# A change to a kernel

A Trainium2 kernel in Tile for eight cores. Each change is traced through the code before it is run; then its result is given, and at the end why.

## The inputs

From the reference program:

~~~python
kernel_name = 'mk_adaln_d1_jaxref_r4_969ac7'
_drawn_inputs = setup_float32
def setup_float32(seed: int=0):
    np.random.seed(seed)
    _w = jnp.asarray
    def _L0_attn_setup():
        import jax, jax.numpy as jnp
        import numpy as np
        HIDDEN = 512
        NUM_HEADS = 16
        HEAD_DIM = HIDDEN // NUM_HEADS
        RANK = 64
        BATCH = 1
        SEQ = 512
        key = jax.random.key(0)
        k1, k2, k3, k4, k5 = jax.random.split(key, 5)
        s_in = 0.02
        return {'hidden_states': jax.random.normal(k1, (BATCH, SEQ, HIDDEN), jnp.float32), 'Wq': jax.random.normal(k2, (RANK, HIDDEN), jnp.float32) * s_in, 'Wk': jax.random.normal(k3, (RANK, HIDDEN), jnp.float32) * s_in, 'Wv': jax.random.normal(k4, (HIDDEN, HIDDEN), jnp.float32) * s_in, 'Wo': jax.random.normal(k5, (HIDDEN, HIDDEN), jnp.float32) * s_in}
    _L0_attn_in = _L0_attn_setup()
    def _L0_ffn_setup():
        import math
        import jax, jax.numpy as jnp
        import numpy as np
        DIM = 512
        RANK = 8
        B, T = (4, 1024)
        def _orthogonal(key, n):
            a = jax.random.normal(key, (n, n), dtype=jnp.float32)
            q, r = jnp.linalg.qr(a)
            q = q * jnp.sign(jnp.diagonal(r))[None, :]
            return q
        key = jax.random.key(0)
        kx, kf = jax.random.split(key)
        x = jax.random.normal(kx, (B, T, DIM), dtype=jnp.float32)
        fkeys = jax.random.split(kf, RANK)
        factors = jnp.stack([_orthogonal(fkeys[r], DIM) * (r + 1) ** (-0.5) for r in range(RANK)])
        bias = jnp.zeros((DIM,), dtype=jnp.float32)
        return {'x': x, 'factors': factors, 'bias': bias}
    _L0_ffn_in = _L0_ffn_setup()
    _L0_c = _w((lambda *s: np.random.randn(*s).astype(np.float32) * 0.05)(4, 512))
    _L0_wmod = _w((lambda *s: np.random.randn(*s).astype(np.float32) * 0.05)(512, 6 * 512) * 512 ** (-0.5))
    _d = {'L0_attn_hidden_states': _L0_attn_in['hidden_states'], 'L0_attn_Wq': _L0_attn_in['Wq'], 'L0_attn_Wk': _L0_attn_in['Wk'], 'L0_attn_Wv': _L0_attn_in['Wv'], 'L0_attn_Wo': _L0_attn_in['Wo'], 'L0_ffn_factors': _L0_ffn_in['factors'], 'L0_ffn_bias': _L0_ffn_in['bias'], 'L0_c': _L0_c, 'L0_wmod': _L0_wmod}
    _x0 = _d['L0_attn_hidden_states']
    _d['L0_attn_hidden_states'] = jax.random.normal(jax.random.fold_in(jax.random.key(0), 1), (4, 1024, 512), dtype=_x0.dtype)
    del _x0
    return _d
def setup_float32(seed=0):
    import zlib
    import numpy as np
    out = dict(_drawn_inputs(seed))
    spreads = {'L0_ffn_bias': (0.0, 0.877)}
    factors = {'L0_attn_Wq': 7.96, 'L0_attn_Wk': 7.449, 'L0_attn_Wv': 7.243, 'L0_attn_Wo': 7.234}
    for name, (base, spread) in spreads.items():
        noise = np.random.default_rng([zlib.crc32(name.encode()), seed]).standard_normal(out[name].shape)
        drawn = base * np.exp(spread * noise) if base else spread * noise
        out[name] = jnp.asarray(drawn.astype(out[name].dtype))
    for name, factor in factors.items():
        out[name] = (out[name] * factor).astype(out[name].dtype)
    return out
def setup_inputs():
    return {k: jnp.asarray(v).astype(jnp.bfloat16) for k, v in setup_float32(0).items()}
~~~

## The kernel

This version passes the check below.

~~~python
from concourse import bass, mybir
from concourse.libnrt import (
    PhysicalAddress,
    get_dma_mask_from_physical,
    logical_to_physical_core_id,
)
from concourse.kernels.custom_comms.operand import DstId, remote_transfer
from concourse.masks import make_identity
F32 = mybir.dt.float32
BF16 = mybir.dt.bfloat16
F16 = mybir.dt.float16
ALU = mybir.AluOpType
ACTF = mybir.ActivationFunctionType
ET = mybir.EngineType
AX = mybir.AxisListType
P = 128
D = 512
EPS = 1e-5
MAX_SCALE = 64.0
def input_shard_spec():
    cores = ("core_a", "core_b", "hbm")
    return {
        "L0_attn_hidden_states": (("core_a", "core_b"), "hbm", None),
        "L0_attn_Wo": (("core_b", "hbm"), None),
        "L0_ffn_factors": (None, ("core_b", "hbm"), None),
        "L0_wmod": (None, cores),
    }
class Route:
    def __init__(self, arm):
        self.arm = arm
        self.rank = arm.logical % 8
        self.first = arm.logical - self.rank
    def phys(self, rank):
        return logical_to_physical_core_id(self.first + rank, self.arm.node_id_4)
    def mask(self, rank):
        return get_dma_mask_from_physical(self.arm.pa.phys, self.phys(rank))
    def mask_between(self, src, dst):
        return get_dma_mask_from_physical(self.phys(src), self.phys(dst))
    def dst(self, rank):
        pa = PhysicalAddress.from_phys(self.phys(rank))
        return DstId(rid=pa.rid, pnc=pa.pnc)
    def die_masks(self):
        first = self.rank - self.rank % 4
        taken, res = 0, {}
        for k in sorted(
            range(first, first + 4), key=lambda k: (bin(self.mask(k)).count("1"), k)
        ):
            free = self.mask(k) & ~taken
            mine = [e for e in range(16) if free >> e & 1][:4]
            assert len(mine) == 4
            res[k] = sum(1 << e for e in mine)
            taken |= res[k]
        return res
def arms(tc, engines):
    for arm in tc.SwitchCoreId(engines, n=256):
        yield Route(arm)
def kernel(tc, ins, outs):
    nc = tc.nc
    with (
        tc.sbuf_pool(name="const", bufs=1) as cp,
        tc.sbuf_pool(name="work", bufs=2) as wp,
        tc.psum_pool(name="ps", bufs=1) as pp,
        tc.manual_schedule(
            engines={ET.PE, ET.Activation, ET.DVE, ET.Pool, ET.SP}
        ),
    ):
        build(tc, nc, ins, outs[0], cp, wp, pp)
def build(tc, nc, ins, out, cp, wp, pp):
    def ps(tag, shape, dt, name):
        return pp.tile(shape, dt, name=name, tag=tag)
    def sb(shape, dt, name):
        return cp.tile(shape, dt, name=name)
    c_sb = sb([4, D], BF16, "c_sb")
    x_sb = sb([P, 4, D], BF16, "x_sb")
    wm_sb = sb([P, 4, 384], BF16, "wm_sb")
    wqk_sb = sb([P, D], BF16, "wqk_sb")
    wo_sb = sb([P, D], BF16, "wo_sb")
    wv_sb = sb([P, 4, D], BF16, "wv_sb")
    f_sb = sb([P, 8, D], BF16, "f_sb")
    bias_sb = sb([P, D], BF16, "bias_sb")
    x_in = ins["L0_attn_hidden_states"]
    nc.scalar.dma_start(out=c_sb[:], in_=ins["L0_c"][:, :])
    nc.sync.dma_start(out=x_sb[:, 0, :], in_=x_in[0, 0:P, :])
    nc.sync.dma_start(
        out=wm_sb[:], in_=ins["L0_wmod"][:, :].rearrange("(t p) c -> p t c", p=P)
    )
    for t in range(1, 4):
        nc.sync.dma_start(out=x_sb[:, t, :], in_=x_in[0, t * P : (t + 1) * P, :])
    nc.sync.dma_start(out=wqk_sb[0:64, :], in_=ins["L0_attn_Wq"][:, :])
    nc.sync.dma_start(out=wqk_sb[64:128, :], in_=ins["L0_attn_Wk"][:, :])
    nc.sync.dma_start(out=wo_sb[:], in_=ins["L0_attn_Wo"][:, :])
    for h in range(2):
        nc.sync.dma_start(
            out=wv_sb[:, :, h * 256 : (h + 1) * 256],
            in_=ins["L0_attn_Wv"][:, h * 256 : (h + 1) * 256].rearrange("(t p) d -> p t d", p=P),
        )
    id_b = sb([P, P], BF16, "id_b")
    id_h = sb([P, P], F16, "id_h")
    ones_row = sb([1, P], F16, "ones_row")
    ones_col = sb([P, 1], BF16, "ones_col")
    ones_sq = sb([P, P], BF16, "ones_sq")
    mhalf = sb([P, 4], F32, "mhalf")
    wake = sb([1, 1], F32, "wake")
    make_identity(nc, id_b[:])
    nc.vector.memset(wake[:], 0.0)
    nc.vector.memset(ones_row[:], 1.0)
    nc.vector.memset(ones_col[:], 1.0)
    nc.vector.memset(mhalf[:], -0.5)
    nc.vector.memset(ones_sq[:], 1.0)
    nc.scalar.activation(wake[:], wake[:], ACTF.Exp)
    nc.vector.tensor_copy(id_h[:], id_b[:])
    zeros = sb([P, D], BF16, "zeros")
    nc.vector.memset(zeros[:], 0.0)
    def spin(n):
        for _ in range(n):
            nc.tensor.matmul(idle_ps[:], lhsT=id_b[:], rhs=zeros[:], start=True, stop=True)
    def load_factors(lo, hi):
        nc.vector.memset(f_sb[0:1, lo:hi, 0:1], 0.0)
        for g in range(lo, hi, 2):
            nc.sync.dma_start(
                out=f_sb[:, g : g + 2, :],
                in_=ins["L0_ffn_factors"][g : g + 2, :, :].rearrange("r d e -> d r e"),
            )
    mrow = sb([1, 3072], F16, "mrow")
    grow = sb([8, 384], BF16, "grow")
    wvo = sb([P, 4, 4, P], BF16, "wvo")
    fsum = sb([P, 4, D], BF16, "fsum")
    ka = [sb([65, D], F16, f"ka{h}") for h in range(2)]
    vp = [sb([P, 4, D], BF16, f"vp{h}") for h in range(2)]
    recv = sb([P, 8, 4, D], BF16, "recv")
    qa = sb([65, D], F16, "qa")
    kb = sb([P, D], F16, "kb")
    q2 = sb([P, D], F16, "q2")
    for h in range(2):
        nc.vector.memset(ka[h][64:65, :], MAX_SCALE)
    idle_ps = ps("x", [P, D], F32, "idle_ps")
    shared = [mrow, grow, wvo, fsum, ka[1], kb, vp[1], recv]
    with tc.collective(
        replica_groups=[list(range(8))], shared_outs=[s[:] for s in shared], sems=18
    ) as cc:
        s_mod, s_g, s_wvo, s_f, s_k = cc.sems[0:5]
        s_v = cc.sems[5:8]
        s_o = cc.sems[8:17]
        s_l = cc.sems[17]
        spin(3)
        ct_ps = ps("r", [P, 4, 4], BF16, "ct_ps")
        for t in range(4):
            nc.tensor.transpose(
                ct_ps[:, t, :], c_sb[:, t * P : (t + 1) * P], id_b[0:4, 0:4]
            )
        ce = sb([P, 4, 4], F32, "ce")
        sct = sb([P, 4, 4, 2], BF16, "sct")
        nc.scalar.activation(ce[:], ct_ps[:], ACTF.Exp, scale=-1.0)
        st = sb([P, 4, 6], F32, "st")
        ag = sb([P, 4, 2], F32, "ag")
        rstd = sb([P, 4], F32, "rstd")
        ve = sb([P, 4], F32, "ve")
        xn = sb([P, 4, D], F16, "xn")
        xt = sb([P, 4, D], F16, "xt")
        def stats(t):
            nc.vector.bn_stats(st[:, t, :], x_sb[:, t, :])
            nc.vector.bn_aggr(ag[:, t, :], st[:, t, :])
        def rsq(sl):
            nc.vector.tensor_scalar_add(ve[:, sl], ag[:, sl, 1], EPS)
            nc.gpsimd.tensor_tensor(
                out=rstd[:, sl], in0=ve[:, sl], in1=mhalf[:, sl], op=ALU.pow
            )
        def norm(t):
            nc.vector.tensor_scalar(
                out=xn[:, t, :], in0=x_sb[:, t, :], scalar1=ag[:, t, 0:1],
                scalar2=rstd[:, t : t + 1], op0=ALU.subtract, op1=ALU.mult,
            )
        def xpose(t, tag, eng):
            tp = ps(tag, [P, 4, P], F16, f"tp{t}")
            for dt in range(4):
                nc.tensor.transpose(tp[:, dt, :], xn[:, t, dt * P : (dt + 1) * P], id_h[:])
            o = xt[:, :, t * P : (t + 1) * P]
            if eng is nc.scalar:
                nc.scalar.copy(o, tp[:])
            else:
                nc.vector.tensor_copy(o, tp[:])
        stats(0)
        nc.vector.tensor_scalar_add(ce[:], ce[:], 1.0)
        nc.vector.reciprocal(ce[:], ce[:])
        for k in range(2):
            nc.vector.tensor_tensor(out=sct[:, :, :, k], in0=ct_ps[:], in1=ce[:], op=ALU.mult)
        spin(2)
        m_ps = ps("y", [8, 384], F32, "m_ps")
        for t in range(4):
            nc.tensor.matmul(
                m_ps[:], lhsT=sct[:, t, :, :].rearrange("p b k -> p (b k)"),
                rhs=wm_sb[:, t, :], start=t == 0, stop=t == 3,
            )
        spin(2)
        nc.vector.bn_stats(st[:, 1, :], x_sb[:, 1, :])
        nc.vector.bn_stats(st[:, 2, :], x_sb[:, 2, :])
        nc.vector.bn_aggr(ag[:, 1, :], st[:, 1, :])
        rsq(slice(0, 2))
        load_factors(0, 8)
        nc.vector.bn_stats(st[:, 3, :], x_sb[:, 3, :])
        nc.vector.bn_aggr(ag[:, 2, :], st[:, 2, :])
        mv = sb([8, 384], F16, "mv")
        mg = sb([8, 384], BF16, "mg")
        nc.scalar.copy(mv[:], m_ps[:])
        nc.scalar.copy(mg[:], m_ps[:])
        for src, dst, sem, to in (
            (mv, mrow, s_mod, "R S c -> S () (R c)"), (mg, grow, s_g, "R S c -> S R c")
        ):
            inc = cc.remote_dma_broadcast_einops(
                dst[:], src[:], remote_sem=sem, rearrange=to
            )
            cc.wait_inc(sem, inc, acquire=[dst[:]])
        nc.vector.bn_aggr(ag[:, 3, :], st[:, 3, :])
        rsq(slice(2, 4))
        wot = sb([P, 4, P], BF16, "wot")
        wot_ps = ps("s", [P, 4, P], BF16, "wot_ps")
        for ft in range(4):
            nc.tensor.transpose(wot_ps[:, ft, :], wo_sb[:, ft * P : (ft + 1) * P], id_b[:])
        nc.scalar.copy(wot[:], wot_ps[:])
        wqkt = sb([P, 4, P], BF16, "wqkt")
        wq_ps = ps("r", [P, 4, P], BF16, "wq_ps")
        for t in range(4):
            nc.tensor.transpose(wq_ps[:, t, :], wqk_sb[:, t * P : (t + 1) * P], id_b[:])
        nc.scalar.copy(wqkt[:], wq_ps[:])
        norm(0)
        norm(1)
        wvo_ps = ps("y", [P, 4, P], F32, "wvo_ps")
        def fuse(dts):
            for dt in dts:
                for ft in range(4):
                    nc.tensor.matmul(
                        wvo_ps[:, dt, :], lhsT=wv_sb[:, ft, dt * P : (dt + 1) * P],
                        rhs=wot[:, ft, :], start=ft == 0, stop=ft == 3,
                    )
        one = ones_row[0:1, 0:1]
        mc_ps = ps("r", [P, 4, 4], F32, "mc_ps")
        def columns(k, ch, row, unit):
            for t in range(4):
                o = ch * D + t * P
                nc.tensor.matmul(
                    mc_ps[:, k, t : t + 1], lhsT=row[0:1, o : o + P], rhs=unit,
                    start=True, stop=True,
                )
        fuse((0, 1))
        xpose(0, "t", nc.scalar)
        norm(2)
        norm(3)
        xpose(1, "o", nc.scalar)
        columns(0, 1, mrow, one)
        columns(1, 0, mrow, one)
        fuse((2, 3))
        mcol = sb([P, 4, 4], F32, "mcol")
        msh = sb([P, 4], F16, "msh")
        nc.vector.tensor_scalar_add(mcol[:, 0, :], mc_ps[:, 0, :], 1.0)
        nc.vector.tensor_copy(msh[:], mc_ps[:, 1, :])
        nc.vector.tensor_copy(mcol[:, 1, :], mc_ps[:, 1, :])
        wvo_my = sb([P, 4, P], BF16, "wvo_my")
        nc.scalar.copy(wvo_my[:], wvo_ps[:])
        def send(pairs):
            for rt in arms(tc, [ET.Pool]):
                for to, src, dst, sem in pairs:
                    if to == "die":
                        masks = rt.die_masks()
                    else:
                        masks = {rt.rank ^ 1: rt.mask(rt.rank ^ 1)}
                    cc.remote_dma_fused(
                        [
                            remote_transfer(
                                dst_ids=[rt.dst(k)], dma_engine_mask=masks[k],
                                remote_sem=sem.sem, src=src, dst=dst(rt),
                            )
                            for k in masks
                        ]
                    )
        send([("die", wvo_my[:], lambda rt: wvo[:, rt.rank % 4, :, :], s_wvo)])
        cc.wait_inc(s_wvo, 16, acquire=[wvo[:]])
        wqm = sb([P, 4, P], F16, "wqm")
        for t in range(4):
            nc.vector.tensor_scalar(
                out=wqm[:, t, :], in0=wqkt[:, t, :], scalar1=mcol[:, 0, t : t + 1],
                scalar2=None, op0=ALU.mult,
            )
        qb_ps = ps("s", [P, 1], F32, "qb_ps")
        for t in range(4):
            nc.tensor.matmul(
                qb_ps[:], lhsT=wqkt[:, t, :], rhs=msh[:, t : t + 1], start=t == 0, stop=t == 3
            )
        qb = sb([P, 1], F32, "qb")
        nc.vector.tensor_copy(qb[:], qb_ps[:])
        xpose(2, "x", nc.vector)
        xpose(3, "t", nc.scalar)
        gs = sb([8, 384], BF16, "gs")
        ga = sb([8, 384], BF16, "ga")
        qk_ps = [ps(tag, [P, 256], F32, f"qk_ps{tag}") for tag in ("o", "y")]
        def queries(h):
            for dt in range(4):
                nc.tensor.matmul(
                    qk_ps[h][:], lhsT=wqm[:, dt, :], rhs=xt[:, dt, h * 256 : (h + 1) * 256],
                    start=dt == 0, stop=dt == 3,
                )
        queries(0)
        columns(2, 4, mrow, one)
        columns(3, 3, mrow, one)
        queries(1)
        ht = sb([P, 4, D], F16, "ht")
        def mod(dt):
            nc.vector.tensor_scalar(
                out=ht[:, dt, :], in0=xt[:, dt, :], scalar1=mcol[:, 0, dt : dt + 1],
                scalar2=mcol[:, 1, dt : dt + 1], op0=ALU.mult, op1=ALU.add,
            )
        g_bc = [sb([P, D], BF16, f"g_bc{k}") for k in range(2)]
        def evac_act(dst, lo, h, to=0):
            nc.scalar.activation(
                dst[to : to + 64, h * 256 : (h + 1) * 256], qk_ps[h][lo : lo + 64, :], ACTF.Identity,
                bias=qb[lo : lo + 64, :],
            )
        def evac_dve(dst, lo, h):
            nc.vector.tensor_scalar(
                out=dst[0:64, h * 256 : (h + 1) * 256], in0=qk_ps[h][lo : lo + 64, :],
                scalar1=qb[lo : lo + 64, :], scalar2=None, op0=ALU.add,
            )
        def mod_act(dt):
            nc.scalar.activation(
                ht[:, dt, :], xt[:, dt, :], ACTF.Identity, bias=mcol[:, 1, dt : dt + 1],
                scale=mcol[:, 0, dt : dt + 1],
            )
        evac_act(ka[0], 64, 0)
        nc.vector.tensor_scalar(
            out=gs[:], in0=grow[:], scalar1=0.0, scalar2=-0.5, op0=ALU.is_ge, op1=ALU.add
        )
        nc.vector.tensor_tensor(out=ga[:], in0=grow[:], in1=gs[:], op=ALU.mult)
        nc.vector.tensor_scalar(
            out=ga[:], in0=ga[:], scalar1=0.125, scalar2=4.0, op0=ALU.max, op1=ALU.mult
        )
        nc.vector.tensor_tensor(out=ga[:], in0=ga[:], in1=gs[:], op=ALU.mult)
        def gate_rows(k, ch):
            first = ch * D // 384
            cut = 384 * (first + 1) - ch * D
            nc.sync.dma_start(
                out=g_bc[k][:, 0:cut],
                in_=ga[first : first + 1, 384 - cut :].unsqueeze(1).to_broadcast([1, P, cut]),
            )
            nc.sync.dma_start(
                out=g_bc[k][:, cut:],
                in_=ga[first + 1 : first + 2, 0 : D - cut].unsqueeze(1).to_broadcast([1, P, D - cut]),
            )
        gate_rows(0, 2)
        f2 = sb([P, 2, D], F16, "f2")
        nc.vector.tensor_tensor(
            out=f2[:], in0=f_sb[:, 0:2, :], in1=f_sb[:, 2:4, :], op=ALU.add
        )
        mod(0)
        mod_act(3)
        evac_dve(ka[0], 64, 1)
        send(
            [
                ("peer", ka[0][0:64, :], lambda rt: ka[1][0:64, :], s_k),
                ("peer", ka[0][0:64, :], lambda rt: kb[64:128, :], s_k),
            ]
        )
        cc.wait_inc(s_k, 32, acquire=[ka[1][0:64, :], kb[64:128, :]])
        nc.vector.memset(bias_sb[0:1, 0:1], 0.0)
        nc.sync.dma_start(
            out=bias_sb[:], in_=ins["L0_ffn_bias"][:].unsqueeze(0).to_broadcast([P, D])
        )
        gate_rows(1, 5)
        mod(1)
        mod_act(2)
        evac_act(qa, 0, 0)
        evac_act(qa, 0, 1)
        evac_act(q2, 0, 0, 64)
        evac_act(q2, 0, 1, 64)
        for k, add in ((2, 1.0), (3, 0.0)):
            nc.vector.tensor_scalar(
                out=mcol[:, k, :], in0=mc_ps[:, k, :], scalar1=add, scalar2=8.0 ** -0.5,
                op0=ALU.add, op1=ALU.mult,
            )
        cbsb = sb([P, 4, P], F16, "cbsb")
        def cb_rows():
            nc.gpsimd.tensor_scalar(
                out=cbsb[:, :, 0:64], in0=mcol[:, 2, :].unsqueeze(2).to_broadcast([P, 4, 64]),
                scalar1=1.0 / D, scalar2=None, op0=ALU.mult,
            )
            nc.gpsimd.tensor_copy(
                cbsb[:, :, 64:128], mcol[:, 3, :].unsqueeze(2).to_broadcast([P, 4, 64])
            )
        f_my = sb([P, D], BF16, "f_my")
        f_ps = ps("x", [P, D], F32, "f_ps")
        for g in range(4, 6):
            nc.tensor.matmul(f_ps[:], lhsT=id_b[:], rhs=f_sb[:, g, :], start=g == 4, stop=False)
        for g in range(2):
            nc.tensor.matmul(f_ps[:], lhsT=id_h[:], rhs=f2[:, g, :], start=False, stop=False)
        for g in range(6, 8):
            nc.tensor.matmul(f_ps[:], lhsT=id_b[:], rhs=f_sb[:, g, :], start=False, stop=g == 7)
        v_t = {}
        def project(t, dts=range(4)):
            if t not in v_t:
                v_t[t] = ps("tyxr"[t], [P, 4, P], F32, f"v_ps{t}")
            for dt in dts:
                nc.tensor.matmul(
                    v_t[t][:], lhsT=ht[:, dt, t * P : (t + 1) * P], rhs=wvo[:, :, dt, :],
                    start=dt == 0, stop=dt == 3,
                )
        def values(t):
            if t not in v_t:
                project(t)
            nc.vector.tensor_tensor(
                out=vp[0][:, t, :], in0=v_t[t][:].rearrange("p a b -> p (a b)"), in1=g_bc[0][:],
                op=ALU.mult,
            )
        def send_values(ts, sem):
            send(
                [("peer", vp[0][:, t, :], (lambda rt, t=t: vp[1][:, t, :]), sem) for t in ts]
            )
            cc.wait_inc(sem, 16 * len(ts), acquire=[vp[1][:, t, :] for t in ts])
        s_t = {}
        nms, pts, o_t, r_t, x2s, x2bs, rs2s, h2s = {}, {}, {}, {}, {}, {}, {}, {}
        def scores(i):
            s_ps = ps("s", [P, 2, D], F32, f"s_ps{i}")
            for h, (q, k, rows) in enumerate(
                ((qa, ka[0], slice(0, 64)), (q2, kb, slice(64, 128)))
            ):
                nc.tensor.matmul(
                    s_ps[:, h, :], lhsT=q[rows, i * P : (i + 1) * P], rhs=k[rows, :],
                    start=True, stop=True,
                )
            s_t[i] = s_ps
        def row_max(i):
            nm = nms[i] = wp.tile([P, 1], BF16, name="nm")
            nc.vector.tensor_reduce(
                out=nm[:], in_=s_t[i][:], axis=AX.XY, op=ALU.max, negate=True
            )
        def shift(i):
            rows = s_t[i][:, 0, 0:P]
            nc.tensor.matmul(
                rows, lhsT=nms[i][:].to_broadcast([P, P]), rhs=id_b[:], start=True, stop=True
            )
            nc.scalar.mul(qa[64:65, i * P : (i + 1) * P], rows[0:1, :], 1.0 / MAX_SCALE)
        def probs(i):
            t_ps = ps("t", [P, 8, P], F32, f"t_ps{i}")
            for jt in range(8):
                nc.tensor.matmul(
                    t_ps[:, jt, :], lhsT=ka[jt // 4][:, (jt % 4) * P : (jt % 4 + 1) * P],
                    rhs=qa[:, i * P : (i + 1) * P], start=True, stop=True,
                )
            pt = wp.tile([P, 8, P], BF16, name="pt")
            nc.scalar.activation(pt[:], t_ps[:], ACTF.Exp)
            pts[i] = pt
        rinvs = {}
        def row_sum(i):
            r_ps = ps("x", [P, 1], F32, f"r_ps{i}")
            for jt in range(8):
                nc.tensor.matmul(
                    r_ps[:], lhsT=pts[i][:, jt, :], rhs=ones_col[:], start=jt == 0, stop=jt == 7
                )
            rinvs[i] = wp.tile([P, 1], F32, name="rinv")
            nc.vector.reciprocal(rinvs[i][:], r_ps[:])
        def attend(i, jts, cols=None):
            if (i, cols) not in o_t:
                tag = "s" if cols == 1 else "or"[i % 2]
                o_t[i, cols] = ps(tag, [P, D], F32, f"o_ps{i}_{cols}")
            sl = slice(0, D) if cols is None else slice(cols * 256, cols * 256 + 256)
            for jt in jts:
                nc.tensor.matmul(
                    o_t[i, cols][:, sl], lhsT=pts[i][:, jt, :], rhs=vp[jt // 4][:, jt % 4, sl],
                    start=jt == 0, stop=jt == 7,
                )
        def resid(i, cols=None):
            sl = slice(0, D) if cols is None else slice(cols * 256, cols * 256 + 256)
            if i not in x2s:
                x2s[i] = wp.tile([P, D], F16, name="x2", bufs=3)
            nc.vector.scalar_tensor_tensor(
                out=x2s[i][:, sl], in0=o_t[i, cols][:, sl], scalar=rinvs[i][:],
                in1=x_sb[:, i, sl], op0=ALU.mult, op1=ALU.add,
            )
        st2s = {}
        def stats2(i, parts=1):
            if i not in st2s:
                st2s[i] = wp.tile([P, 2, 6], F32, name="st2")
            ag2 = wp.tile([P, 2], F32, name="ag2")
            ve2 = wp.tile([P, 1], F32, name="ve2")
            rs2 = wp.tile([P, 1], F32, name="rs2")
            if parts == 1:
                nc.vector.bn_stats(st2s[i][:, 0, :], x2s[i][:])
            else:
                nc.vector.bn_stats(st2s[i][:, 1, :], x2s[i][:, 256:512])
            nc.vector.bn_aggr(ag2[:], st2s[i][:, 0:parts, :])
            nc.vector.tensor_scalar_add(ve2[:], ag2[:, 1:2], EPS)
            nc.gpsimd.tensor_tensor(out=rs2[:], in0=ve2[:], in1=mhalf[:, 0:1], op=ALU.pow)
            rs2s[i] = rs2
        def rest(i, cols=slice(0, D)):
            if i not in x2bs:
                x2bs[i] = wp.tile([P, D], F32, name="x2b", bufs=3)
            nc.gpsimd.tensor_tensor(
                out=x2bs[i][:, cols], in0=x2s[i][:, cols], in1=b1_bc[:, cols], op=ALU.add
            )
        def turn(i, dts=range(4), tag="x"):
            t2 = ps(tag, [P, 4, P], F16, f"t2_{i}_{dts[0]}")
            if i not in h2s:
                h2s[i] = wp.tile([P, 4, P], F16, name="h2")
            lo, hi = dts[0], dts[-1] + 1
            for dt in dts:
                nc.tensor.transpose(t2[:, dt, :], x2s[i][:, dt * P : (dt + 1) * P], id_h[:])
            nc.scalar.copy(h2s[i][:, lo:hi, :], t2[:, lo:hi, :])
        outr = out[:, :, :].rearrange("b (h t p) d -> (b h) t p d", h=2, t=4)
        def mix(i, y, dts, cols=slice(0, D)):
            for dt in dts:
                nc.tensor.matmul(
                    y[:, cols], lhsT=h2s[i][:, dt, :], rhs=fc[:, dt, cols],
                    start=dt == 0, stop=dt == 3,
                )
        def finish(i, y, cols=slice(0, D)):
            nc.vector.scalar_tensor_tensor(
                out=recv[:, 0, i, cols], in0=y[:, cols], scalar=rs2s[i][:],
                in1=x2bs[i][:, cols], op0=ALU.mult, op1=ALU.add,
            )
        def gather(i, parts, local=None, after=None):
            for rt in arms(tc, [ET.Pool]):
                for cols, sems in parts if rt.rank else ():
                    sem = sems[rt.rank // 4 if len(sems) == 2 else 0]
                    cc.remote_dma_fused(
                        [
                            remote_transfer(
                                dst_ids=[rt.dst(0)], dma_engine_mask=rt.mask(0),
                                remote_sem=sem.sem, src=recv[:, 0, i, cols],
                                dst=recv[:, rt.rank, i, cols],
                            )
                        ],
                        local_sem=local,
                    )
                if rt.rank and after:
                    j, sem = after
                    cc.wait_inc(
                        sem, bin(rt.mask(0)).count("1"),
                        acquire_for_writing=[recv[:, 0, j, :]], block_collective=True,
                    )
        def store(pieces):
            for rt in arms(tc, [ET.Pool, ET.SP]):
                for i, cols, sem, lo, hi in () if rt.rank else pieces:
                    first = max(lo, 1)
                    n = sum(bin(rt.mask_between(s, 0)).count("1") for s in range(first, hi))
                    cc.wait_inc(sem, n, acquire=[recv[:, first:hi, i, cols]])
                    nc.sync.dma_start(
                        out=outr[lo:hi, i, :, cols].rearrange("r p d -> p r d"),
                        in_=recv[:, lo:hi, i, cols],
                    )
        def ffn(i, sems):
            y = ps("y", [P, D], F32, f"y_ps{i}")
            mix(i, y, range(4))
            finish(i, y)
            gather(i, [(full, sems)])
        full, left, right = slice(0, D), slice(0, 256), slice(256, D)
        fg = sb([P, 4, D], BF16, "fg")
        fs = sb([P, 4, D], BF16, "fs")
        fc = sb([P, 4, D], BF16, "fc")
        cm = sb([P, D], BF16, "cm")
        bb = sb([P, D], F32, "bb")
        bg = sb([P, D], F32, "bg")
        b1_bc = sb([P, D], F32, "b1_bc")
        def gain(t):
            if t == 0:
                nc.scalar.mul(fs[:, t, :], fg[:, t, :], mcol[:, 2, t : t + 1])
            else:
                nc.vector.tensor_scalar(
                    out=fs[:, t, :], in0=fg[:, t, :], scalar1=mcol[:, 2, t : t + 1],
                    scalar2=None, op0=ALU.mult,
                )
        nc.scalar.copy(f_my[:], f_ps[:])
        send([("die", f_my[:], lambda rt: fsum[:, rt.rank % 4, :], s_f)])
        cc.wait_inc(s_f, 16, acquire=[fsum[:]])
        cb_rows()
        project(0)
        scores(0)
        row_max(0)
        project(1)
        values(0)
        project(2, (0, 1))
        shift(0)
        project(2, (2,))
        probs(0)
        project(2, (3,))
        values(1)
        send_values([0, 1], s_v[0])
        values(2)
        send_values([2], s_v[1])
        scores(1)
        row_max(1)
        project(3)
        values(3)
        send_values([3], s_v[2])
        nc.gpsimd.tensor_tensor(out=bg[:], in0=bias_sb[:], in1=g_bc[1][:], op=ALU.mult)
        row_sum(0)
        nc.vector.tensor_tensor(
            out=fg[:], in0=fsum[:], in1=g_bc[1][:].unsqueeze(1).to_broadcast([P, 4, D]),
            op=ALU.mult,
        )
        attend(0, (0, 1, 2))
        shift(1)
        gain(0)
        attend(0, (4, 5))
        probs(1)
        gain(1)
        gain(2)
        gain(3)
        attend(0, (6, 3, 7))
        cm_ps = ps("y", [P, D], F32, "cm_ps")
        for t in range(4):
            nc.tensor.matmul(
                cm_ps[:], lhsT=cbsb[:, t, :], rhs=fg[:, t, :], start=t == 0, stop=t == 3
            )
        resid(0)
        stats2(0)
        scores(2)
        nc.scalar.copy(cm[0:64, :], cm_ps[0:64, :])
        nc.scalar.copy(cm[64:128, :], cm_ps[0:64, :])
        nc.scalar.copy(bb[0:64, :], cm_ps[64:128, :])
        nc.scalar.copy(bb[64:128, :], cm_ps[64:128, :])
        nc.gpsimd.tensor_tensor(out=b1_bc[:], in0=bb[:], in1=bg[:], op=ALU.add)
        rest(0)
        row_sum(1)
        row_max(2)
        nc.vector.tensor_tensor(
            out=fc[:], in0=fs[:], in1=cm[:].unsqueeze(1).to_broadcast([P, 4, D]),
            op=ALU.subtract,
        )
        attend(1, (0, 1, 2))
        turn(0)
        attend(1, (3, 4))
        shift(2)
        attend(1, (5,))
        probs(2)
        ffn(0, s_o[0:1])
        attend(1, (6, 7))
        resid(1)
        rest(1)
        scores(3)
        row_sum(2)
        row_max(3)
        stats2(1)
        attend(2, (0, 1, 2))
        turn(1)
        attend(2, (3, 4))
        shift(3)
        attend(2, (5,))
        probs(3)
        ffn(1, s_o[1:3])
        store([(0, full, s_o[0], 0, 8)])
        attend(2, (6, 7))
        resid(2)
        rest(2)
        row_sum(3)
        stats2(2)
        attend(3, range(6), 0)
        turn(2)
        attend(3, range(6, 8), 0)
        attend(3, range(3), 1)
        resid(3, 0)
        st2s[3] = wp.tile([P, 2, 6], F32, name="st2")
        nc.vector.bn_stats(st2s[3][:, 0, :], x2s[3][:, left])
        y_2 = ps("y", [P, D], F32, "y_2")
        mix(2, y_2[:], range(4))
        finish(2, y_2[:])
        rest(3, left)
        gather(2, [(full, s_o[3:5])], s_l)
        store([(1, full, s_o[1], 0, 4), (1, full, s_o[2], 4, 8)])
        turn(3, range(0, 2))
        attend(3, range(3, 8), 1)
        resid(3, 1)
        rest(3, right)
        stats2(3, 2)
        y_l = ps("t", [P, 2, D], F32, "y_l")
        y_r = ps("o", [P, D], F32, "y_r")
        mix(3, y_l[:, 0, :], range(0, 2), left)
        mix(3, y_r[:], range(0, 2), right)
        turn(3, range(2, 4), "r")
        mix(3, y_l[:, 0, :], range(2, 4), left)
        mix(3, y_r[:], range(2, 4), right)
        finish(3, y_l[:, 0, :], left)
        finish(3, y_r[:], right)
        gather(3, [(left, s_o[5:7]), (right, s_o[7:9])], after=(2, s_l))
        store(
            [
                (2, full, s_o[3], 0, 4), (2, full, s_o[4], 4, 8),
                (3, left, s_o[5], 0, 4), (3, right, s_o[7], 0, 4),
                (3, left, s_o[6], 4, 8), (3, right, s_o[8], 4, 8),
            ]
        )
~~~

## The check

Each version is built for the chip and then run in the instruction-level simulator with its race detector on. The run must end, and the outputs must be finite and agree with the reference within bounds. A version can fail by a data race, a semaphore race, a deadlock, NaN or inf, wrong values, a read of memory that it has not written, or a refusal by the build. The simulator fills memory that was never written with NaN and refuses most reads of bytes that still belong to an earlier tile. Tile gives a tile its slot at its first write; tiles of one tag take their slots in the order in which the code first writes them, while other ready work may be reordered; a deadlock over slots is found when the kernel is built.

## Change 1, to the kernel above

~~~diff
--- before.py
+++ after.py
@@ -457,7 +457,7 @@
             nc.vector.reciprocal(rinvs[i][:], r_ps[:])
         def attend(i, jts, cols=None):
             if (i, cols) not in o_t:
-                tag = "s" if cols == 1 else "or"[i % 2]
+                tag = "os"[cols] if i == 2 else "rt"[cols] if i == 3 else "or"[i]
                 o_t[i, cols] = ps(tag, [P, D], F32, f"o_ps{i}_{cols}")
             sl = slice(0, D) if cols is None else slice(cols * 256, cols * 256 + 256)
             for jt in jts:
@@ -474,8 +474,11 @@
                 in1=x_sb[:, i, sl], op0=ALU.mult, op1=ALU.add,
             )
         st2s = {}
+        def first_half(i):
+            st2s[i] = wp.tile([P, 2, 6], F32, name="st2")
+            nc.vector.bn_stats(st2s[i][:, 0, :], x2s[i][:, 0:256])
         def stats2(i, parts=1):
-            if i not in st2s:
+            if parts == 1:
                 st2s[i] = wp.tile([P, 2, 6], F32, name="st2")
             ag2 = wp.tile([P, 2], F32, name="ag2")
             ve2 = wp.tile([P, 1], F32, name="ve2")
@@ -636,39 +639,45 @@
         scores(3)
         row_sum(2)
         row_max(3)
+        attend(2, range(6), 0)
+        turn(1)
+        attend(2, (6, 7), 0)
+        resid(2, 0)
+        attend(2, (0, 1), 1)
+        shift(3)
+        attend(2, (2,), 1)
+        turn(2, range(0, 2))
+        probs(3)
         stats2(1)
-        attend(2, (0, 1, 2))
-        turn(1)
-        attend(2, (3, 4))
-        shift(3)
-        attend(2, (5,))
-        probs(3)
+        first_half(2)
+        rest(2, left)
         ffn(1, s_o[1:3])
         store([(0, full, s_o[0], 0, 8)])
-        attend(2, (6, 7))
-        resid(2)
-        rest(2)
+        attend(2, range(3, 8), 1)
+        resid(2, 1)
+        rest(2, right)
         row_sum(3)
-        stats2(2)
-        attend(3, range(6), 0)
-        turn(2)
-        attend(3, range(6, 8), 0)
-        attend(3, range(3), 1)
+        stats2(2, 2)
+        attend(3, range(5), 0)
+        turn(2, range(2, 4))
+        y_2 = ps("y", [P, D], F32, "y_2")
+        mix(2, y_2[:], range(0, 2))
+        attend(3, (5, 6), 0)
+        mix(2, y_2[:], range(2, 4))
+        attend(3, (7,), 0)
+        finish(2, y_2[:])
         resid(3, 0)
-        st2s[3] = wp.tile([P, 2, 6], F32, name="st2")
-        nc.vector.bn_stats(st2s[3][:, 0, :], x2s[3][:, left])
-        y_2 = ps("y", [P, D], F32, "y_2")
-        mix(2, y_2[:], range(4))
-        finish(2, y_2[:])
-        rest(3, left)
+        first_half(3)
         gather(2, [(full, s_o[3:5])], s_l)
         store([(1, full, s_o[1], 0, 4), (1, full, s_o[2], 4, 8)])
+        rest(3, left)
+        attend(3, range(6), 1)
         turn(3, range(0, 2))
-        attend(3, range(3, 8), 1)
+        attend(3, (6, 7), 1)
         resid(3, 1)
         rest(3, right)
         stats2(3, 2)
-        y_l = ps("t", [P, 2, D], F32, "y_l")
+        y_l = ps("s", [P, 2, D], F32, "y_l")
         y_r = ps("o", [P, D], F32, "y_r")
         mix(3, y_l[:, 0, :], range(0, 2), left)
         mix(3, y_r[:], range(0, 2), right)
~~~

### Trace

1. The diff, hunk by hunk.
   - `attend`: the tag choice changes. i=0 gives "o", i=1 gives "r", i=2 gives "o"/"s" by `cols`, and i=3 gives "r"/"t".
   - `first_half(i)` is new (allocates `st2`, runs bn_stats over columns 0:256). `stats2` now allocates only when `parts == 1`.
   - Main sequence after `row_max(3)`: `attend(2)` is split into halves, `turn(2)` is split in two, and `shift(3)`, `probs(3)`, `stats2(1)`, `y_2`, `gather(2)` and `rest(3)` change place.
   - `y_l` moves from tag "t" to tag "s".

2. PSUM inventory, with `pp` at bufs=1. "s" holds [P, 2, D] F32, 4096 bytes, 2 banks. "t" holds [P, 8, P] F32, 4096 bytes, 2 banks. "x", "r", "y" and "o" take one bank each. The total is 8 banks, and the change adds no tag and enlarges none. The Trainium skill's PSUM page gives 8 banks of 2 KiB per partition, so space holds exactly as before.

3. Tag indexing. `"os"[cols]` needs an integer for i=2, and every new `attend(2, ...)` call passes 0 or 1. The same holds for i=3. `attend(0, ...)` and `attend(1, ...)` pass no `cols` and take "o" and "r". The key `(i, cols)` matches what `resid(2, 0)`, `resid(2, 1)`, `resid(3, 0)` and `resid(3, 1)` look up. No lookup fails.

4. Accumulation bits. `attend(2, ..., 0)` writes columns 0:256 of its "o" tile, and `attend(2, ..., 1)` writes columns 256:512 of a separate tile under "s". They are in different banks, so the `start` of one cannot clear the bits of the other. In `y_2` the order is dt 0, 1, then 2, 3 in one bank, with start only at dt=0. Interleaving with `attend(3, ..., 0)` in "r" touches another bank. This is sound.

5. SBUF statistics. For i=1, `stats2(1)` allocates `st2`. For i=2, `first_half(2)` allocates and writes row 0, and `stats2(2, 2)` writes row 1 before bn_aggr reads rows 0:2. For i=3, `first_half(3)` and `stats2(3, 2)` do the same. `x2s[2][:, 0:256]` is written by `resid(2, 0)` before `first_half(2)`, and columns 256:512 by `resid(2, 1)` before `stats2(2, 2)`. With two `st2` slots, `st2s[3]` reuses the slot of i=1, whose reader bn_aggr comes earlier. No unwritten read.

6. Other pool slots. `pt` has 2 slots: `probs(3)` takes that of pts[1], last read by `attend(1, (6, 7))`, while pts[2] stays live for `attend(2, range(3, 8), 1)`. `rinv`: `row_sum(3)` takes the slot of i=1, finished by `resid(1)`. `h2`: `turn(2, range(0, 2))` takes the slot of i=0, read in `ffn(0)`, while h2s[1] remains for `ffn(1)`. All release earlier in the code.

7. Tag "o": `o_ps0` is read by `resid(0)`, then `o_ps2_0` is written by `attend(2, range(6), 0)` and read by `resid(2, 0)`, then `y_r`. Each first write follows the last reader of its predecessor. Tag "r": `o_ps1` ends at `resid(1)`, `o_ps3_0` ends at `resid(3, 0)`, then `turn(3, range(2, 4), "r")`. Tag "y": `y_ps1` ends in `finish(1, y)` before `y_2`. Tag "x": `r_ps2`, `turn(1)`, `turn(2)`, `r_ps3`, `turn(2)`, `turn(3)` each finish before the next. Tag "t": `t_ps3` ends with the Exp in `probs(3)`, well before `attend(3, range(6), 1)`.

8. Tag "s". The tile `s_ps3` is first written by `scores(3)` and read by `row_max(3)`. Its later uses are in `shift(3)`: `rows = s_t[i][:, 0, 0:P]`, a matmul into `rows`, then `nc.scalar.mul(qa[64:65, ...], rows[0:1, :], 1.0 / MAX_SCALE)`. So `s_ps3` lives until that scalar read. The new order is:
   `attend(2, (0, 1), 1)`
   `shift(3)`
   `attend(2, (2,), 1)`
   The first of these first-writes `o_ps2_1` under tag "s". Is `s_ps3` already free there?

9. It is not. With one slot for "s", the matmul jt=0 of `attend(2, (0, 1), 1)` needs `s_ps3` released, which needs `scalar.mul` of `shift(3)`, which needs the `shift(3)` matmul. That matmul stands after the `attend` matmul on the same TensorE. The kernel opens `tc.manual_schedule(engines={ET.PE, ET.Activation, ET.DVE, ET.Pool, ET.SP})`, which names PE, so PE instructions keep the code's order. The Trainium skill's TensorE page states that MATMULs are not reordered and only LDWEIGHTS is pulled ahead, so the chip cannot break the circle either.

10. Could another line close it? Moving `shift(3)` ahead would require PE work reordered despite the manual schedule. In the earlier version every reuse of "s" after an `s_ps` tile follows its shift: `scores(1)` after `shift(0)`, `scores(2)` after `shift(1)`, `scores(3)` after `shift(2)`, `attend(3, range(3), 1)` after `shift(3)`. Nothing there depended on such a reordering. No second buffer exists, since `pp` has bufs=1 and `ps` passes no override. The circle stays open: o_ps2_1 write → release of s_ps3 → scalar.mul → shift(3) matmul → o_ps2_1 write by PE order.

11. The remaining place: `y_l` in "s" follows `resid(2, 1)`, the last reader of `o_ps2_1`, so it adds no second circle. The `gather(2)`, `store` and `s_l` calls keep their relative order and counts: `gather(2, ..., s_l)` precedes `gather(3, ..., after=(2, s_l))`. No semaphore count changes.

12. Weighing. Tags, statistics, accumulation and semaphores hold. The one fault is the slot of tag "s", wanted by `attend(2, (0, 1), 1)` before `shift(3)` has finished with `s_ps3`. It occurs in any schedule that keeps PE in code order, and is met when slots are assigned, before any data moves. The forecast is a deadlock over slots found at build; a small doubt remains over whether the scheduler may lift `shift(3)` ahead.

Verdict before the run: it deadlocks (chance of passing: 8 in 100).

### Result

The version deadlocked.

~~~text
concourse.bass_interp.DeadlockException: Deadlock detected!
Tile o_ps2_1_2853 (needed by I-2854, InstMatmult from kernel.py::464) is waiting for a slot of tag 's' of pool 'ps' (bufs=1); all of that tag's slots are held by s_ps3_2819.
If the tiles on a line above must be live at the same time, raise bufs= for their tag or give some of them another tag.
Core 0, ins I-2855, InstMatmult from kernel.py::464 deadlocked waiting for instruction I-2854, InstMatmult from kernel.py::464 to start in instruction I-2855
Core 0, ins I-2856, InstMatmult from kernel.py::435 deadlocked waiting for instruction I-2855, InstMatmult from kernel.py::464 to start in instruction I-2856
Core 0, ins I-2857, InstActivation from kernel.py::438 deadlocked waiting for instruction I-2856, InstMatmult from kernel.py::435 to complete in instruction I-2857
Core 0, ins I-2858, InstMatmult from kernel.py::464 deadlocked waiting for instruction I-2855, InstMatmult from kernel.py::464 to start in instruction I-2858
Core 0, ins I-2858, InstMatmult from kernel.py::464 deadlocked waiting for instruction I-2856, InstMatmult from kernel.py::435 to start in instruction I-2858
Core 0, ins I-2861, InstMatmult from kernel.py::506 deadlocked waiting for instruction I-2858, InstMatmult from kernel.py::464 to start in instruction I-2861
Core 0, ins I-2862, InstMatmult from kernel.py::506 deadlocked waiting for instruction I-2861, InstMatmult from kernel.py::506 to start in instruction I-2862
Core 0, ins I-2863, InstTensorCopy from kernel.py::507 deadlocked waiting for instruction I-2862, InstMatmult from kernel.py::506 to complete in instruction I-2863
Core 0, ins I-2863, InstTensorCopy from kernel.py::507 deadlocked waiting for instruction I-2861, InstMatmult from kernel.py::506 to complete in instruction I-2863
Core 0, ins I-2863, InstTensorCopy from kernel.py::507 deadlocked waiting for instruction I-2857, InstActivati
~~~

## Trying a fix

Steps 8 and 9 found it: I-2854 and I-2855 are the matmuls of `attend(2, (0, 1), 1)`, I-2856 and I-2857 the matmul and the `scalar.mul` of `shift(3)`, which still uses s_ps3_2819. `shift(3)` must precede the first write of o_ps2_1_2853; the split and its tags can stay.

~~~diff
--- before.py
+++ after.py
@@ -644,6 +644,6 @@
         attend(2, (6, 7), 0)
         resid(2, 0)
+        shift(3)
         attend(2, (0, 1), 1)
-        shift(3)
         attend(2, (2,), 1)
         turn(2, range(0, 2))
~~~

After the swap `s_ps3` ends with the `scalar.mul` before TensorE needs the slot, and `shift(3)` itself needs only `row_max(3)`, which stands earlier. PSUM space, tile sizes and semaphore counts are unchanged. The risk is a second fault behind this one: "x" with the split `turn(2)`, "t" with `o_ps3_1`, "s" with `y_l`, and the slots of `h2`, `st2` and `rinv` were recounted, and each earlier tile's last reader precedes the reuse. Chance of passing: 90 in 100.

The patched version passed the check.

The run confirms that the swap is enough: it cures the fault and adds no order beyond what the single slot asks; it was not run on a chip. The forecast's "needs only `row_max(3)`" is too narrow: the shift matmul also reads `id_b` and stands behind `attend(2, (6, 7), 0)` on PE. The patch gives up two right-half matmuls ahead of the shift. The tag line of `attend` is another place to mend.

## Why change 1 failed

The rule is that a tag with bufs=1 has one slot, held until the last use of the tile in it, and that a manually scheduled engine cannot pass an instruction that waits for that slot. It comes from the message and from the code. Before the change, query tile 2 had a single tile under "o", and the next tile in "s" after `s_ps3` was first written by `attend(3, range(3), 1)`, after `shift(3)`.

On a chip. The build stops while the instructions are being ordered, so no program exists and nothing reaches a chip.

The trace in hindsight. The forecast was right, and steps 8 and 9 decided it. Step 2's banks recount to 8 (2 + 2 + 1 + 1 + 1 + 1). Step 10's list of reuses of "s" after each shift agrees with the code.

The result settles step 12's doubt whether the scheduler may lift `shift(3)` ahead: it did not.

Steps 4 to 7 and 11 found no second fault. The patched version keeps the change's tags, split statistics, interleaved `y_2` and `y_l` under "s", and its pass supports those steps.

To carry over. When a change gives a tile another tag of a one-slot pool under a manual schedule, find the last use of the tile now in that slot and check that neither that use nor anything it depends on stands after the new tile's first write on the same engine, or waits for that write in another way.
